# A change to a kernel

A Trainium2 kernel in raw Bass. Each change is traced through the code before it is run; then its result is given, and at the end why.

## The inputs

The reference program's inputs, by name, type and shape:

~~~text
x: float32 [8, 512, 512]
ctx_1024: float32 [8, 77, 512]
mask_SxS2_bk1: bool [512, 77]
mask_BxS2_bf0: bool [8, 77]
L0_attn_W_in: float32 [2048, 512]
L0_attn_W_conv: float32 [1024, 1, 4]
L0_attn_b_conv: float32 [1024]
L0_attn_W_xproj: float32 [64, 1024]
L0_attn_W_dt: float32 [1024, 32]
L0_attn_b_dt: float32 [1024]
L0_attn_A_log: float32 [1024, 16]
L0_attn_D: float32 [1024]
L0_attn_W_out: float32 [512, 1024]
L0_xattn_Wq: float32 [512, 512]
L0_xattn_bq: float32 [512]
L0_xattn_Wk: float32 [512, 512]
L0_xattn_bk: float32 [512]
L0_xattn_Wv: float32 [512, 512]
L0_xattn_bv: float32 [512]
L0_xattn_Wo: float32 [512, 512]
L0_xattn_bo: float32 [512]
L0_ffn_W_r: float32 [512, 512]
L0_ffn_W_k: float32 [512, 512]
L0_ffn_W_v: float32 [512, 512]
L0_ffn_mu_r: float32 [512]
L0_ffn_mu_k: float32 [512]
~~~

## The kernel

This version passes the check below. Parts that the changes do not touch are left out, as marked.

~~~python
import concourse.bass as bass
from concourse import mybir
from contextlib import ExitStack
FP32 = mybir.dt.float32
U8 = mybir.dt.uint8
ALU = mybir.AluOpType
ACT = mybir.ActivationFunctionType
AX = mybir.AxisListType
P = 128
EPS = 1e-5
def mamba_pass(nc, x, x_t, c_dram, w_u, w_res, w_conv, b_conv, w_x, w_dt, a_log, d_skip, w_out, ident_d, x1):
    NB, T, DM = x.shape
    DI = w_u.shape[2]
    NS = a_log.shape[2]
    KT = DM // P
    ND = DI // P
    TT = T // P
    TAPS = w_conv.shape[2]
    TP = TAPS - 1
    DTR = 32
    B0, C0 = DTR + 1, DTR + 1 + NS
    NU = NS // 2
    NC = NU // 2
    H = P // 2
# ... lines 25 to 30 stand in the diff
    MERGES = 3
    SUMS = (4, 5, 7)
    FREED_BY_MERGE = {0: 0, 1: 0, 2: 1, 3: 1, 6: 2}
    NEEDS_MERGE = {4: 1, 5: 1, 7: 2}
    NSUM = len(SUMS)
    BANK_A, BANK_B = 6, 7
    ctx = ExitStack()
    with ctx:
        def sb(name, shape, dt=FP32):
            return ctx.enter_context(nc.sbuf_tensor("mamba_" + name, shape, dt))
        def sem(name):
            return ctx.enter_context(nc.semaphore(name))
        wu = [sb(f"wu{i}", [P, KT, P]) for i in range(2)]
        wres = [sb(f"wres{i}", [P, KT, P]) for i in range(2)]
        wout = sb("wout", [P, ND, DM])
        wx = sb("wx", [P, ND, P])
        wdt = sb("wdt", [P, ND, P])
        wcv = sb("wcv", [P, ND, TAPS])
        bcv = sb("bcv", [P, ND])
        a_neg = sb("a_neg", [P, ND, NS])
        dsk = sb("dsk", [P, ND])
        ident = sb("ident", [P, P])
        eye2 = sb("eye2", [P, H])
        small = sb("small", [P, 8])
        eps, tick, rstd = small[:, 0:1], small[:, 1:2], small[:, 4:4 + TT]
        xt = [sb(f"xt{i}", [P, KT, T]) for i in range(2)]
        u = [sb(f"u{i}", [P, ND, T]) for i in range(2)]
        gate = [sb(f"gate{i}", [P, T]) for i in range(2)]
        delta = sb("delta", [P, ND, T])
        diag_b = sb("diag_b", [P, NU, TT, H, 2])
# ... lines 61 to 67 left out
        xres = sb("xres", [P, TT, DM])
        st6 = sb("st6", [P, TT, 6])
        mv = sb("mv", [P, TT, 2])
# ... lines 71 to 80 left out
        taps = sem("taps")
        u_ready = sem("u_ready")
        x_proj = sem("x_proj")
        xdbl_ready = sem("xdbl_ready")
        bt_proj = sem("bt_proj")
        bcol_ready = sem("bcol_ready")
        diag_ready = sem("diag_ready")
        c_stored = sem("c_stored")
        c_loaded = [sem(f"c_loaded{p}") for p in range(NC)]
        dt_proj = sem("dt_proj")
        delta_ready = sem("delta_ready")
        r_proj = sem("r_proj")
        r_taken = sem("r_taken")
        v_ready = sem("v_ready")
        vt_proj = sem("vt_proj")
        vt_ready = sem("vt_ready")
        da_ready = sem("da_ready")
        dbu_ready = sem("dbu_ready")
        scanned = sem("scanned")
        c_done = sem("c_done")
        merged = [sem(f"merged{p}") for p in range(MERGES)]
        summed = sem("summed")
        yt_ready = sem("yt_ready")
        y_back = sem("y_back")
        y_taken = sem("y_taken")
        yg_ready = sem("yg_ready")
        x_loaded = sem("x_loaded")
        o1_proj, o2_proj = sem("o1_proj"), sem("o2_proj")
        z1_done, z2_done = sem("z1_done"), sem("z2_done")
# ... lines 110 to 115 stand in the diff
        rest_loads = [(wx[:], w_x), (wdt[:], w_dt.rearrange("d p q -> p d q")), (dsk[:], d_skip), (wout[:], w_out)]
        def in_blocks(row):
            return row.rearrange("p (i b t) -> p i b t", i=2, b=TT)
        def y_bank(g):
            return 4 + g % 2
        def dt_bank(b, d):
            if d >= EARLY:
                return y_bank(d)
            if b == 0:
                return d
            return (BANK_A, BANK_B, y_bank(5), y_bank(4))[d]
        block = ctx.enter_context(nc.Block())
        @block.sync
        def _(sp):
            def load_wu(n):
                if n >= 2:
                    sp.wait_ge(u_proj, n - 1)
                j = n % ND
                sp.dma_start(wu[n % 2][:], w_u[:, :, j * P:(j + 1) * P]).then_inc(wu_loaded[n % 2], 16)
            def load_wres(g):
                if g >= 2:
                    sp.wait_ge(r_proj, g - 1)
                sp.dma_start(wres[g % 2][:], w_res[g % ND]).then_inc(wres_loaded[g % 2], 16)
            def load_xt(b):
                if b >= 2:
                    sp.wait_ge(r_proj, (b - 1) * ND)
                sp.dma_start(xt[b % 2][:], x_t[b]).then_inc(xt_loaded[b % 2], 16)
            def store_c(b):
                sp.wait_ge(xdbl_ready, b + 1)
# ... lines 145 to 148 left out
            def load_c(b, p):
                if b >= 1:
                    sp.wait_ge(c_done, (b * ND - 1) * NU + 2 * p + 2)
# ... lines 152 to 156 left out
            def store(b, tb):
                sp.wait_ge(normed, b * TT + tb + 1)
                sp.dma_start(x1[b, tb * P:(tb + 1) * P, :], xres[:, tb, :]).then_inc(stored, 16)
            def load_x(b):
                if b >= 1:
                    sp.wait_ge(stored, 16 * TT * b)
                for tb in range(TT):
                    sp.dma_start(xres[:, tb, :], x[b, tb * P:(tb + 1) * P, :]).then_inc(x_loaded, 16)
            for dst, src in first_loads:
                sp.dma_start(dst[:], src).then_inc(w_loaded, 16)
            load_wu(0)
            load_xt(0)
            load_wu(1)
            for dst, src in rest_loads:
                sp.dma_start(dst, src).then_inc(w_rest_loaded, 16)
            for g in range(2):
                load_wres(g)
            load_xt(1)
            for n in range(2, ND):
                load_wu(n)
            store_c(0)
            for p in range(NC):
                load_c(0, p)
            for n in range(ND, ND + 2):
                load_wu(n)
            for b in range(NB):
                feeds = b + 1 < NB
                for d in range(ND):
                    g = b * ND + d
                    n = (b + 1) * ND + 2 * d
                    if d == ND - 1 and feeds:
                        load_c(b + 1, 0)
                    if feeds and d < 4:
# ... lines 190 to 203 stand in the diff
                    if d == ND - 1 and feeds:
                        for p in range(1, NC):
                            load_c(b + 1, p)
            for tb in range(TT):
                store(NB - 1, tb)
            sp.wait_ge(stored, 16 * TT * NB)
        @block.tensor
        def _(pe):
            def u_product(n, bank, kts):
                b, j = n // ND, n % ND
                if kts[0] == 0:
                    pe.wait_ge(xt_loaded[b % 2], 16 * (b // 2 + 1))
                    pe.wait_ge(wu_loaded[n % 2], 16 * (n // 2 + 1))
                    if b == 0:
                        if j >= 4:
                            pe.wait_ge(taps, TP * (n - 3))
                    elif j > 0:
                        pe.wait_ge(taps, TP * n)
                    elif b >= 2:
                        pe.wait_ge(z1_done, (b - 2) * TT + 3)
                for kt in kts:
                    m = nc.tensor.matmul(ps[:, bank, :], wu[n % 2][:, kt, :], xt[b % 2][:, kt, :], start=(kt == 0),
                                         stop=(kt == KT - 1))
                if kts[-1] == KT - 1:
                    m.then_inc(u_proj, 1)
            def x_product(b, js):
                if js[0] == 0:
                    pe.wait_ge(taps, TP * (b * ND + ND))
                for j in js:
                    pe.wait_ge(u_ready, b * ND + j + 1)
                    m = nc.tensor.matmul(ps[:, BANK_A, :], wx[:, j, :], u[b % 2][:, j, :], start=(j == 0),
                                         stop=(j == ND - 1))
                if js[-1] == ND - 1:
                    m.then_inc(x_proj, 1)
            def b_columns(b):
                pe.wait_ge(xdbl_ready, b + 1)
                for tb in range(TT):
                    for i in range(2):
                        t0 = (i * TT + tb) * H
                        m = nc.tensor.matmul(ps[i * H:(i + 1) * H, BANK_A, tb * P:tb * P + NS], xdbl[:, t0:t0 + H],
                                             ident[:, B0:B0 + NS], start=True, stop=True, tile_position=(0, i * H))
                m.then_inc(bt_proj, 1)
            def dt_product(b, d):
                if d >= EARLY:
                    if d == 4:
# ... lines 249 to 256 stand in the diff
                    elif d == 1:
                        pe.wait_ge(r_taken, (b - 1) * ND + 6)
                    elif d == 2:
                        pe.wait_ge(vt_ready, (b - 1) * ND + 7)
                    else:
                        pe.wait_ge(y_taken, (b - 1) * ND + 5)
                nc.tensor.matmul(ps[:, dt_bank(b, d), :], wdt[:, d, :], xdbl[:], start=True,
                                 stop=True).then_inc(dt_proj, 1)
            def res_product(g, kts):
                b, d = g // ND, g % ND
                if kts[0] == 0:
                    pe.wait_ge(wres_loaded[g % 2], 16 * (g // 2 + 1))
                    if d == 0:
                        if b >= 1:
                            pe.wait_ge(z1_done, b * TT)
                    elif d == 6 and b + 1 < NB:
                        pe.wait_ge(delta_ready, (b + 1) * ND + 2)
                    elif d == 7:
                        pe.wait_ge(z1_done, b * TT + 2)
                    else:
                        pe.wait_ge(r_taken, g)
                for kt in kts:
                    m = nc.tensor.matmul(ps[:, BANK_B, :], wres[g % 2][:, kt, :], xt[b % 2][:, kt, :], start=(kt == 0),
                                         stop=(kt == KT - 1))
                if kts[-1] == KT - 1:
                    m.then_inc(r_proj, 1)
            def v_transposes(g):
# ... lines 284 to 293 stand in the diff
                for tb in range(TT):
                    m = nc.tensor.transpose(ps[:, y_bank(g - 1), tb * P:(tb + 1) * P],
                                            v[:, tb].rearrange("p i t -> p (i t)"), ident[:])
                m.then_inc(vt_proj, 1)
            def b_products(q):
                g, k = q // NU, q % NU
                s = q % 2
                if k == 0:
                    pe.wait_ge(vt_ready, g + 1)
                if g % ND == 0:
                    pe.wait_ge(diag_ready, (g // ND) * NU + k + 1)
                if q >= 2:
                    pe.wait_ge(scanned, q - 1)
                for tb in range(TT):
                    for i in range(2):
                        m = nc.tensor.matmul(ps[:, 2 * s + i, tb * P:(tb + 1) * P],
                                             v_t[g % 2][i * H:(i + 1) * H, tb * P:(tb + 1) * P],
                                             diag_b[i * H:(i + 1) * H, k, tb].rearrange("p t n -> p (t n)"),
                                             start=True, stop=True, tile_position=(i * H, 0))
                m.then_inc(dbu_ready, 1)
            def state_sum(g, k):
                b, d = g // ND, g % ND
                if k == SUMS[0]:
                    if g + 1 < NG:
# ... lines 318 to 327 stand in the diff
                r = (g * NU + k) % NR
                for i in range(2):
                    for tb in range(TT):
                        m = nc.tensor.matmul(ps[:, y_bank(g), tb * P:(tb + 1) * P],
                                             ring[:, r, i, tb * P:(tb + 1) * P], ident[:], is_transpose=True,
                                             start=(k == SUMS[0] and i == 0 and tb == 0),
                                             stop=(k == SUMS[-1] and i == 1 and tb == TT - 1), skip_group_check=True)
                m.then_inc(summed, 1)
            def y_transposes(g):
                pe.wait_ge(yt_ready, g + 1)
                for tb in range(TT):
                    m = nc.tensor.transpose(ps[:, y_bank(g), tb * P:(tb + 1) * P], y_t[:, tb * P:(tb + 1) * P],
                                            ident[:])
                m.then_inc(y_back, 1)
            def out_first(b, tb, ds):
                bank = BANK_A if tb % 2 == 0 else BANK_B
                if ds[0] == 0:
                    if tb == 0:
                        if b + 1 < NB:
                            pe.wait_ge(delta_ready, (b + 1) * ND + 1)
                        else:
                            pe.wait_ge(z1_done, (b - 1) * TT + 3)
                    elif tb == 2:
                        pe.wait_ge(z1_done, b * TT + 1)
                    else:
                        pe.wait_ge(r_taken, b * ND + 7 + tb // 2)
                for d in ds:
                    pe.wait_ge(yg_ready, b * ND + d + 1)
                    m = nc.tensor.matmul(ps[:, bank, :], u[b % 2][:, d, tb * P:(tb + 1) * P], wout[:, d, :],
                                         start=(d == 0), stop=(d == MOST[tb] - 1))
                if ds[-1] == MOST[tb] - 1:
                    m.then_inc(o1_proj, 1)
            def out_second(b, tb, bank):
                for d in range(MOST[tb], ND):
                    pe.wait_ge(yg_ready, b * ND + d + 1)
                    m = nc.tensor.matmul(ps[:, bank, :], u[b % 2][:, d, tb * P:(tb + 1) * P], wout[:, d, :],
                                         start=(d == MOST[tb]), stop=(d == ND - 1))
                m.then_inc(o2_proj, 1)
            def step(b, d, k):
                g = b * ND + d
                q = g * NU + k
                feeds, back = b + 1 < NB, b >= 1
                if q + 1 < TOTAL:
# ... lines 371 to 376 left out
                if feeds and d < 4:
                    n = (b + 1) * ND + 2 * d
                    if k < 2:
                        u_product(n, BANK_A, [2 * k, 2 * k + 1])
                    if k in (4, 5):
                        u_product(n + 1, BANK_A, [2 * k - 8, 2 * k - 7])
                if k == 2:
                    res_product(g, [0, 1])
                if k == (6 if d < 5 else 4):
                    res_product(g, [2, 3])
                if feeds and d == 4:
                    if k in (1, 2):
                        x_product(b + 1, [2 * k - 2, 2 * k - 1])
                    if k in (4, 5):
                        x_product(b + 1, [2 * k - 4, 2 * k - 3])
                    if k == 7:
                        b_columns(b + 1)
                if d >= MOST[0] + 1:
                    tb = 2 * (d - MOST[0] - 1)
                    if k < 2:
                        out_first(b, tb, [2 * k, 2 * k + 1] if tb else [[0, 1], [2]][k])
                    if k in (4, 5):
                        out_first(b, tb, [k if tb else k - 1])
                    if k == 6:
                        out_first(b, tb + 1, [0, 1, 2])
                    if k == 7:
                        out_first(b, tb + 1, list(range(3, MOST[tb + 1])))
                if k == 4 and g >= 1:
                    y_transposes(g - 1)
# ... lines 406 to 412 stand in the diff
                        dt_product(b + 1, e)
                if back and (d, k) == (0, 7):
                    pe.wait_ge(vt_ready, g + 2)
                    out_second(b - 1, 0, y_bank(g))
# ... lines 417 to 428 stand in the diff
            pe.wait_ge(w_rest_loaded, 16 * len(rest_loads))
            x_product(0, range(ND))
            pe.wait_ge(xdbl_ready, 1)
            for d in range(EARLY):
                dt_product(0, d)
            b_columns(0)
            v_transposes(0)
            pe.wait_ge(delta_ready, EARLY)
            b_products(0)
            for b in range(NB):
                for d in range(ND):
                    for k in range(NU):
                        step(b, d, k)
            for k in SUMS:
                state_sum(NG - 1, k)
            y_transposes(NG - 1)
            for tb in range(TT):
                out_second(NB - 1, tb, tb)
        @block.scalar
        def _(act):
            def exp_tables():
                nc.scalar.preload_act_table_set("natural_log_exp_and_others")
            def last_tap(n, bank):
                b, j = n // ND, n % ND
                act.wait_ge(u_proj, n + 1)
                if b >= 2:
# ... lines 455 to 460 stand in the diff
            def silu_u(n):
                b, j = n // ND, n % ND
                act.wait_ge(taps, TP * (n + 1))
                nc.scalar.activation(u[b % 2][:, j, :], u[b % 2][:, j, :], ACT.Silu).then_inc(u_ready, 1)
            def take_xdbl(b):
                act.wait_ge(x_proj, b + 1)
                if b >= 1:
                    act.wait_ge(c_stored, 16 * b)
                nc.scalar.activation(xdbl[:], ps[:, BANK_A, :], ACT.Identity,
                                     bias=ident[:, DTR:DTR + 1]).then_inc(xdbl_ready, 1)
            def softplus(b, d):
                act.wait_ge(dt_proj, b * ND + d + 1)
                nc.scalar.activation(delta[:, d, :], ps[:, dt_bank(b, d), :], ACT.Softplus).then_inc(delta_ready, 1)
            def take_vt(g):
                act.wait_ge(vt_proj, g + 1)
                nc.scalar.copy(v_t[g % 2][:], ps[:, y_bank(g - 1), :]).then_inc(vt_ready, 1)
            def decay(q):
                g, k = q // NU, q % NU
                d = g % ND
                if k == 0:
                    act.wait_ge(delta_ready, g + 1)
                if q >= NR:
                    g0, k0 = (q - NR) // NU, (q - NR) % NU
                    if k0 in SUMS:
                        act.wait_ge(summed, g0 * NSUM + SUMS.index(k0) + 1)
                    else:
                        act.wait_ge(merged[FREED_BY_MERGE[k0]], 16 * (g0 + 1))
                for i in range(2):
                    a = nc.scalar.activation(ring[:, q % NR, i, :], delta[:, d, :], ACT.Exp,
                                             scale=a_neg[:, d, 2 * k + i:2 * k + i + 1])
                a.then_inc(da_ready, 1)
            def take_res(g):
                act.wait_ge(r_proj, g + 1)
                if g >= 2:
                    act.wait_ge(yg_ready, g - 1)
                nc.scalar.activation(gate[g % 2][:], ps[:, BANK_B, :], ACT.Silu).then_inc(r_taken, 1)
            def take_yt(g):
                act.wait_ge(summed, (g + 1) * NSUM)
                if g >= 1:
                    act.wait_ge(y_back, g)
                nc.scalar.copy(y_t[:], ps[:, y_bank(g), :]).then_inc(yt_ready, 1)
            def rstd_of(b, tb):
                i = b * (TT // 2) + tb // 2
                act.wait_ge(stats, 2 * (b * TT + tb + 2))
                nc.scalar.activation(rstd[:, tb:tb + 2], mv[:, tb:tb + 2, 1], ACT.Ln, bias=eps[:]).then_inc(rstd_ln, 1)
                act.wait_ge(rstd_ln, i + 1)
                nc.scalar.activation(rstd[:, tb:tb + 2], rstd[:, tb:tb + 2], ACT.Exp, scale=-0.5
                                     ).then_inc(rstd_ready, 1)
            def step(b, d, k):
                g = b * ND + d
                q = g * NU + k
                feeds, back = b + 1 < NB, b >= 1
                n = (b + 1) * ND + 2 * d
# ... lines 514 to 527 stand in the diff
                    if feeds and d == 4:
                        silu_u(n - 1)
                        exp_tables()
                if k == 5:
                    if g + 1 < NG:
                        take_vt(g + 1)
                    if d >= 5:
                        take_res(g)
                        exp_tables()
                if k == 6 and feeds:
                    if d < 4:
# ... lines 539 to 544 stand in the diff
                        silu_u(n - 1)
                    if feeds and d < 4:
                        silu_u(n)
                    if d == 2:
                        for e in (4, 5):
                            softplus(b, e)
                    exp_tables()
                if k == 7 and d == 5 and feeds:
# ... lines 553 to 560 stand in the diff
            for j in range(ND):
                last_tap(j, j % 4)
                if j >= 1:
                    silu_u(j - 1)
            silu_u(ND - 1)
            take_xdbl(0)
            for d in range(EARLY):
                softplus(0, d)
            take_vt(0)
            exp_tables()
            for q in range(AHEAD):
                decay(q)
            for b in range(NB):
                for d in range(ND):
                    for k in range(NU):
                        step(b, d, k)
# ... lines 577 to 582 stand in the diff
                b, j = n // ND, n % ND
                lag = c + 1
                if c == 0:
                    dve.wait_ge(tap_last, n + 1)
                else:
                    dve.wait_ge(taps, n * TP + c)
                nc.vector.scalar_tensor_tensor(u[b % 2][:, j, lag:], ps[:, bank, 0:T - lag],
                                               wcv[:, j, TP - lag:TAPS - lag], u[b % 2][:, j, lag:],
                                               ALU.mult, ALU.add).then_inc(taps, 1)
            def take_bcol(b):
                dve.wait_ge(bt_proj, b + 1)
                nc.vector.tensor_copy(b_col[:], ps[:, BANK_A, :].rearrange("p (a c) -> p a c", a=TT)[:, :, 0:NS]
                                      ).then_inc(bcol_ready, 1)
            def make_diag(b, k):
                dve.wait_ge(bcol_ready, b + 1)
                nc.vector.tensor_tensor(diag_b[:, k], eye2[:].unsqueeze(1).unsqueeze(3).broadcast_to([P, TT, H, 2]),
                                        b_col[:, :, 2 * k:2 * k + 2].unsqueeze(2).broadcast_to([P, TT, H, 2]),
                                        ALU.mult).then_inc(diag_ready, 1)
            def scan(q):
                s = q % 2
                dve.wait_ge(dbu_ready, q + 1)
                dve.wait_ge(da_ready, q + 1)
                both = ps[:, 2 * s:2 * s + 2, :].rearrange("p a t -> p (a t)")
                r = q % NR
                for i in range(2):
                    m = nc.vector.tensor_tensor_scan(ring[:, r, i, :], ring[:, r, i, :], both[:, bass.ds(i, T, 2)],
                                                     0.0, ALU.mult, ALU.add)
                m.then_inc(scanned, 1)
            def take_y(g):
                b, d = g // ND, g % ND
                dve.wait_ge(y_back, g + 1)
                nc.vector.scalar_tensor_tensor(u[b % 2][:, d, :], u[b % 2][:, d, :], dsk[:, d:d + 1],
                                               ps[:, y_bank(g), :], ALU.mult, ALU.add).then_inc(y_taken, 1)
            def add_first(b, tb):
                if tb == 0:
                    dve.wait_ge(x_loaded, 16 * TT * (b + 1))
                dve.wait_ge(o1_proj, b * TT + tb + 1)
                nc.vector.tensor_tensor(xres[:, tb, :], ps[:, BANK_A if tb % 2 == 0 else BANK_B, :], xres[:, tb, :],
                                        ALU.add).then_inc(z1_done, 1)
            def add_second(b, tb, bank):
                n = b * TT + tb
                dve.wait_ge(o2_proj, n + 1)
                dve.wait_ge(z1_done, n + 1)
                nc.vector.tensor_tensor(xres[:, tb, :], ps[:, bank, :], xres[:, tb, :], ALU.add).then_inc(z2_done, 1)
                dve.wait_ge(z2_done, n + 1)
                nc.vector.bn_stats(st6[:, tb, :], xres[:, tb, :]).then_inc(stats, 1)
# ... lines 629 to 638 stand in the diff
                feeds, back = b + 1 < NB, b >= 1
                n = (b + 1) * ND + 2 * d
                scan(q)
                if k == 5 and g >= 1:
                    take_y(g - 1)
                if feeds and d < 4:
                    if k == 2:
                        conv_tap(n, BANK_A, 0)
                        conv_tap(n, BANK_A, 1)
                    if k == 3:
                        conv_tap(n, BANK_A, 2)
                    if k == 6:
                        conv_tap(n + 1, BANK_A, 0)
                    if k == 7:
                        conv_tap(n + 1, BANK_A, 1)
                        conv_tap(n + 1, BANK_A, 2)
                if feeds and d == 5 and k == 0:
                    take_bcol(b + 1)
                if feeds and d == ND - 1:
                    make_diag(b + 1, k)
                if back and d == 0 and k == 0:
                    add_first(b - 1, 3)
                if back and (d, k) == (1, 0):
# ... lines 662 to 674 stand in the diff
                    add_first(b, 1)
                if d == 7 and k == 6:
                    add_first(b, 2)
            dve.wait_ge(a_exp, 1)
            nc.vector.tensor_scalar(a_neg[:], a_neg[:], -1.0, None, ALU.mult).then_inc(consts, 1)
            nc.vector.memset(eps[:], EPS).then_inc(consts, 1)
            for i in range(2):
                nc.vector.tensor_copy(eye2[i * H:(i + 1) * H, :], ident[i * H:(i + 1) * H, i * H:(i + 1) * H]
                                      ).then_inc(consts, 1)
            dve.wait_ge(consts, 4)
            for j in range(ND):
                for c in range(TP):
                    conv_tap(j, j % 4, c)
            dve.wait_ge(w_rest_loaded, 16 * len(rest_loads))
            take_bcol(0)
            for k in range(NU):
                make_diag(0, k)
            for b in range(NB):
                for d in range(ND):
                    for k in range(NU):
                        step(b, d, k)
            add_first(NB - 1, TT - 1)
# ... lines 697 to 704 stand in the diff
                b, d = g // ND, g % ND
                pool.wait_ge(delta_ready, g + 1)
                pool.wait_ge(u_ready, g + 1)
                if g >= 1:
                    pool.wait_ge(vt_proj, g)
                nc.gpsimd.tensor_tensor(v[:].rearrange("p b i t -> p i b t"), in_blocks(delta[:, d, :]),
                                        in_blocks(u[b % 2][:, d, :]), ALU.mult).then_inc(v_ready, 1)
            def times_c(q):
                g, k = q // NU, q % NU
                if g % ND == 0 and k % 2 == 0:
                    pool.wait_ge(c_loaded[k // 2], 16 * (g // ND + 1))
                pool.wait_ge(scanned, q + 1)
                nc.gpsimd.tensor_tensor(ring[:, q % NR], ring[:, q % NR], c_row[:, 2 * k:2 * k + 2, :],
                                        ALU.mult).then_inc(c_done, 1)
            def merge(g, p):
                r0, r2, r4, r6 = ((g * NU + k) % NR for k in (0, 2, 4, 6))
                if p == 0:
                    pool.wait_ge(c_done, g * NU + 4)
                    dst, src = ring[:, r2:r2 + 2], ring[:, r0:r0 + 2]
                elif p == 1:
                    pool.wait_ge(c_done, g * NU + 6)
                    pool.wait_ge(merged[0], 16 * (g + 1))
                    dst, src = ring[:, r4:r4 + 2], ring[:, r2:r2 + 2]
                else:
                    pool.wait_ge(c_done, g * NU + 8)
                    dst, src = ring[:, r6 + 1], ring[:, r6]
                nc.gpsimd.dma_start(dst, src, accum_op=ALU.add).then_inc(merged[p], 16)
            def gate_y(g):
                b, d = g // ND, g % ND
                pool.wait_ge(y_taken, g + 1)
                pool.wait_ge(r_taken, g + 1)
                nc.gpsimd.tensor_tensor(u[b % 2][:, d, :], gate[g % 2][:], u[b % 2][:, d, :],
                                        ALU.mult).then_inc(yg_ready, 1)
            pool.wait_ge(consts, 4)
            make_v(0)
            for g in range(NG):
                for k in range(NU):
# ... lines 742 to 745 left out
                    times_c(g * NU + k)
# ... lines 747 to 749 left out
def cross_attention_ffn_pass(nc, x1, ctx_t, attn_mask, pad_mask, wq, wk, wv, wo, bq, bk, bv, bo,
                             wr, wkf, wvf, mu_r, mu_k, ident_d, out):
    NB, T, DM = x1.shape
    NK = ctx_t.shape[2] // NB
    KT = DM // P
    TT = T // P
# ... lines 756 to 777 left out
    with ctx:
        def sb(name, shape, dt=FP32):
            return ctx.enter_context(nc.sbuf_tensor("xf_" + name, shape, dt))
        def sem(name):
            return ctx.enter_context(nc.semaphore("xf_" + name))
# ... lines 783 to 809 left out
        st6, mv, rstd = sb("st6", [P, TT, 6]), sb("mv", [P, TT, 2]), sb("rstd", [P, TT])
# ... lines 811 to 1013 left out
        def _(act):
            act.wait_ge(kv_loaded, 16 * len(kv_loads))
            act.wait_ge(zeroed, 2)
            for half in range(NB // KB):
                for j in range(KT):
                    act.wait_ge(a_filled, half * KT + j + 1)
                    for i in range(HB):
                        r0 = i * DK
                        s = nc.scalar.activation(
                            kbd[r0:r0 + DK, half * KB:(half + 1) * KB, j, i * NK:(i + 1) * NK],
                            ps[r0:r0 + DK, j, 0:KB * NK].rearrange("p (b n) -> p b n", b=KB),
                            ACT.Identity, bias=bk_s[r0:r0 + DK, j:j + 1])
# ... lines 1026 to 1033 left out
            def front_q(b):
                a = front_a(b)
                for j in range(KT):
                    act.wait_ge(a_filled, a + (KT + j + 1))
                    nc.scalar.activation(qt[:, j, :], ps[:, j, :], ACT.Identity,
                                         bias=bq_s[:, j:j + 1]).then_inc(a_taken, 1)
            def rstd_of(stats, n, var, dst, ln_done, done, b):
                act.wait_ge(stats, b * n + n)
                nc.scalar.activation(dst[:], var[:, :, 1], ACT.Ln, bias=eps[:]).then_inc(ln_done, 1)
                act.wait_ge(ln_done, b + 1)
                nc.scalar.activation(dst[:], dst[:], ACT.Exp, scale=-0.5).then_inc(done, 1)
# ... lines 1045 to 1048 left out
            def scale_x2(a, dst, mu):
                for kt in range(KT):
                    act.wait_ge(a_taken, a + (kt + 1))
                    nc.scalar.activation(dst[:, kt, :], x2t[:, kt, 1:], ACT.Copy,
                                         scale=mu[:, kt:kt + 1]).then_inc(scaled, 1)
# ... lines 1054 to 1062 left out
            def rstd_ffn(b):
                rstd_of(z3_stats, 2 * TT, gmv, grstd, rstd3_ln, rstd3, b)
# ... lines 1065 to 1082 left out
            def row(b, par):
                first = isinstance(b, int) and b == 0
                front_x(b)
                if not first:
                    rstd_of(z2_stats, 2 * TT, mv, rstd, rstd2_ln, rstd2, b - 1)
# ... lines 1088 to 1108 left out
            rstd_of(z2_stats, 2 * TT, mv, rstd, rstd2_ln, rstd2, NB - 1)
# ... lines 1110 to 1118 left out
        def _(dve):
# ... lines 1120 to 1125 left out
            nc.vector.tensor_scalar(am[:], am_u[:], MASKED, None, ALU.mult).then_inc(consts, 1)
            nc.vector.tensor_scalar(pm[:], pm_u[:], MASKED, None, ALU.mult).then_inc(consts, 1)
            nc.vector.tensor_scalar(omr[:], mur[:], -1.0, 1.0, ALU.mult, ALU.add).then_inc(consts, 1)
            nc.vector.tensor_scalar(omk[:], muk[:], -1.0, 1.0, ALU.mult, ALU.add).then_inc(consts, 1)
# ... lines 1130 to 1132 left out
            def mix(b, which):
                dst, om = ((xk, omk), (xr, omr))[which]
                for kt in range(KT):
                    dve.wait_ge(scaled, b * (2 * KT) + (which * KT + kt + 1))
                    nc.vector.scalar_tensor_tensor(dst[:, kt, :], x2t[:, kt, 0:T], om[:, kt:kt + 1], dst[:, kt, :],
                                                   ALU.mult, ALU.add).then_inc(mixed, 1)
            def shares_of(b, tb):
# ... lines 1140 to 1144 left out
                nc.vector.tensor_tensor(total[:, tb], total[:, tb], live[:, tb], ALU.mult).then_inc(shares, 1)
                dve.wait_ge(shares, n + 3)
                nc.vector.reciprocal(total[:, tb], total[:, tb]).then_inc(shares, 1)
            def softmax(b, first):
# ... lines 1149 to 1152 left out
                for tb in range(TT):
                    for j in range(KT):
                        dve.wait_ge(v_filled, v + (tb * KT + j + 1))
                        nc.vector.scalar_tensor_tensor(
# ... lines 1157 to 1159 left out
                            ALU.mult, ALU.add).then_inc(v_taken, 1)
# ... lines 1161 to 1169 left out
            def norms(b, par, stats_mv, rs, ready, done):
                dve.wait_ge(ready, b + 1)
                for tb in range(TT):
                    nc.vector.tensor_scalar(xn[par][:, tb, :], xn[par][:, tb, :], stats_mv[:, tb, 0:1],
                                            rs[:, tb:tb + 1], ALU.subtract, ALU.mult).then_inc(done, 1)
            def ffn_out(b, a, v, par):
                dve.wait_ge(a_taken, a + FFN)
                for tb in range(TT):
                    dve.wait_ge(v_filled, v + (tb + 1))
                    nc.vector.tensor_tensor(r_s[:, tb, :], r_s[:, tb, :], ps[:, 4 + tb, :], ALU.mult
# ... lines 1180 to 1188 left out
            def attention_out(b, par):
                v = out_v(b)
                for tb in range(TT):
# ... lines 1192 to 1200 left out
                    nc.vector.bn_aggr(mv[:, tb, :], st6[:, tb, :]).then_inc(z2_stats, 1)
            def row(b, par):
                first = isinstance(b, int) and b == 0
                if not first:
                    norms(b - 1, 1 - par, mv, rstd, rstd2, normed2)
# ... lines 1206 to 1212 left out
            norms(NB - 1, last, mv, rstd, rstd2, normed2)
# ... lines 1214 to 1218 left out
        def _(pool):
# ... lines 1220 to 1228 left out
            def softmax(b):
                def centre(tb):
                    pool.wait_ge(topped, b * TT + tb + 1)
                    nc.gpsimd.tensor_tensor(pr[:, tb], pr[:, tb], top[:, tb].unsqueeze(2).broadcast_to([P, NH, NK]),
                                            ALU.subtract).then_inc(centred, 1)
                def weigh(tb):
                    pool.wait_ge(shares, (b * TT + tb) * 4 + 4)
                    nc.gpsimd.tensor_tensor(pr[:, tb], pr[:, tb], total[:, tb].unsqueeze(2).broadcast_to([P, NH, NK]),
                                            ALU.mult).then_inc(probs, 1)
# ... lines 1238 to 1242 left out
            def squares(b, a):
                for j in range(KT):
                    pool.wait_ge(a_taken, a + (KT + j + 1))
                    nc.gpsimd.tensor_tensor(kf[:, j, :], kf[:, j, :], kf[:, j, :], ALU.mult).then_inc(squared, 1)
# ... lines 1247 to 1313 left out
~~~

## The check

Each version is built for the chip and then run in the instruction-level simulator with its race detector on. The run must end, and the outputs must be finite and agree with the reference within bounds. A version can fail by a data race, a semaphore race, a deadlock, NaN or inf, wrong values, a read of memory that it has not written, or a refusal by the build. The simulator fills memory that was never written with NaN and refuses most reads of bytes that still belong to an earlier tile.

## Change 1, to the kernel above

~~~diff
--- before.py
+++ after.py
@@ -25,6 +25,7 @@
     NG = NB * ND
     TOTAL = NG * NU
     AHEAD = 3
+    DECAYS = ((3,), (), (4,), (5,), (6,), (7, 8), (9,), (10,))
     EARLY = 4
     MOST = (5, 5, 6, 6)
     NR = 10
@@ -110,6 +111,7 @@
         stats = sem("stats")
         rstd_ln = sem("rstd_ln")
         rstd_ready = sem("rstd_ready")
+        shifted = sem("shifted")
         normed = sem("normed")
         stored = sem("stored")
         first_loads = [(ident, ident_d), (wcv, w_conv), (bcv, b_conv), (a_neg, a_log)]
@@ -190,14 +192,14 @@
                         for m in (n + 2, n + 3):
                             if m < NG:
                                 load_wu(m)
-                    if b >= 1 and d in (2, 3):
-                        for tb in (2 * d - 4, 2 * d - 3):
+                    if b >= 1 and d in (2, 4):
+                        for tb in (d - 2, d - 1):
                             store(b - 1, tb)
                     if g + 2 < NG:
                         load_wres(g + 2)
                     if d == ND - 1 and b + 2 < NB:
                         load_xt(b + 2)
-                    if d == 4:
+                    if d == 5:
                         load_x(b)
                     if d == 4 and feeds:
                         store_c(b + 1)
@@ -249,8 +251,10 @@
                         pe.wait_ge(vt_ready, b * ND + 4)
                     elif d == 5:
                         pe.wait_ge(y_taken, b * ND + 2)
+                    elif d == 6:
+                        pe.wait_ge(y_taken, b * ND + 3)
                     else:
-                        pe.wait_ge(delta_ready, b * ND + d - 1)
+                        pe.wait_ge(vt_ready, b * ND + 5)
                 elif b >= 1:
                     if d == 0:
                         pe.wait_ge(bcol_ready, b + 1)
@@ -284,10 +288,10 @@
                 b, d = g // ND, g % ND
                 if g >= 3:
                     pe.wait_ge(y_taken, g - 2)
-                if b >= 1 and d in (2, 3):
-                    pe.wait_ge(z2_done, (b - 1) * TT + 2 * d - 2)
-                if d == 4:
-                    pe.wait_ge(delta_ready, b * ND + 8)
+                if b >= 1 and d in (2, 3, 4):
+                    pe.wait_ge(z2_done, (b - 1) * TT + d)
+                if d in (4, 5):
+                    pe.wait_ge(delta_ready, b * ND + d + 2)
                 if d == 7 and b + 1 < NB:
                     pe.wait_ge(delta_ready, (b + 1) * ND + 4)
                 pe.wait_ge(v_ready, g + 1)
@@ -318,10 +322,12 @@
                         pe.wait_ge(vt_ready, g + 2)
                     else:
                         pe.wait_ge(y_taken, g - 1)
-                    if d < 2 and b >= 1:
-                        pe.wait_ge(z2_done, (b - 1) * TT + 2 * d + 1)
+                    if d == 0 and b >= 1:
+                        pe.wait_ge(z2_done, (b - 1) * TT + 1)
                     elif d == 2:
-                        pe.wait_ge(delta_ready, b * ND + 7)
+                        pe.wait_ge(delta_ready, b * ND + 5)
+                    elif d == 3:
+                        pe.wait_ge(delta_ready, b * ND + 8)
                     elif d == 5 and b + 1 < NB:
                         pe.wait_ge(delta_ready, (b + 1) * ND + 3)
                 pe.wait_ge(merged[NEEDS_MERGE[k]], 16 * (g + 1))
@@ -406,7 +412,7 @@
                 if d == 2 and k == 6:
                     for e in (4, 5):
                         dt_product(b, e)
-                if d == 3 and k < 2:
+                if d == 4 and k < 2:
                     dt_product(b, 6 + k)
                 if feeds and d == 5 and k in (5, 6, 7):
                     for e in {5: [0], 6: [1, 2], 7: [3]}[k]:
@@ -417,12 +423,13 @@
                 if back and (d, k) == (1, 0):
                     pe.wait_ge(y_taken, g - 1)
                     out_second(b - 1, 1, y_bank(g))
-                if back and (d, k) == (1, 6):
-                    pe.wait_ge(vt_ready, g + 2)
+                if back and (d, k) == (2, 0):
+                    pe.wait_ge(y_taken, g - 1)
                     out_second(b - 1, 2, y_bank(g))
-                if back and (d, k) == (1, 7):
-                    pe.wait_ge(y_taken, g)
-                    out_second(b - 1, 3, y_bank(g - 1))
+                if back and (d, k) == (3, 0):
+                    pe.wait_ge(y_taken, g - 1)
+                    pe.wait_ge(delta_ready, b * ND + 6)
+                    out_second(b - 1, 3, y_bank(g))
             pe.wait_ge(w_loaded, 16 * len(first_loads))
             for j in range(ND):
                 u_product(j, j % 4, range(KT))
@@ -455,6 +462,8 @@
                     if j == 0:
                         act.wait_ge(o1_proj, (b - 1) * TT)
                     elif j == MOST[0]:
+                        act.wait_ge(o2_proj, (b - 2) * TT + 2)
+                    elif j == MOST[2]:
                         act.wait_ge(o2_proj, (b - 1) * TT)
                 nc.scalar.activation(u[b % 2][:, j, :], ps[:, bank, :], ACT.Identity, bias=bcv[:, j:j + 1],
                                      scale=wcv[:, j, TP:TAPS]).then_inc(tap_last, 1)
@@ -514,14 +523,12 @@
                 if k == 2:
                     if feeds and d < 4:
                         last_tap(n, BANK_A)
-                    if d == 3:
+                    if d == 4:
                         for e in (6, 7):
                             softplus(b, e)
                         exp_tables()
-                    if back and d == 2:
-                        rstd_of(b - 1, 2)
-                if k == 3 and back and d == 1:
-                    rstd_of(b - 1, 0)
+                if k == 3 and back and d in (1, 3):
+                    rstd_of(b - 1, d - 1)
                 if k == 4:
                     if g >= 1:
                         take_yt(g - 1)
@@ -539,6 +546,9 @@
                         last_tap(n + 1, BANK_A)
                     if d == 4:
                         take_xdbl(b + 1)
+                if k == 6 and back and d in (1, 3):
+                    for tb in (d - 1, d):
+                        norm(b - 1, tb)
                 if k == 7 and d < 5:
                     take_res(g)
                     if feeds and 1 <= d < 4:
@@ -553,8 +563,13 @@
                     for e in range(EARLY):
                         softplus(b + 1, e)
                     exp_tables()
-                if q + AHEAD < TOTAL:
-                    decay(q + AHEAD)
+                for ahead in DECAYS[k]:
+                    if g * NU + ahead < TOTAL:
+                        decay(g * NU + ahead)
+            def norm(b, tb):
+                act.wait_ge(shifted, b * (TT // 2) + tb // 2 + 1)
+                nc.scalar.activation(xres[:, tb, :], xres[:, tb, :], ACT.Identity, bias=mv[:, tb, 0:1],
+                                     scale=rstd[:, tb:tb + 1]).then_inc(normed, 1)
             act.wait_ge(w_loaded, 16 * len(first_loads))
             nc.scalar.activation(a_neg[:], a_neg[:], ACT.Exp).then_inc(a_exp, 1)
             act.wait_ge(consts, 4)
@@ -577,6 +592,8 @@
             take_yt(NG - 1)
             for tb in range(0, TT, 2):
                 rstd_of(NB - 1, tb)
+                for e in (tb, tb + 1):
+                    norm(NB - 1, e)
         @block.vector
         def _(dve):
             def conv_tap(n, bank, c):
@@ -629,10 +646,11 @@
                 dve.wait_ge(stats, 2 * n + 1)
                 nc.vector.tensor_copy(tick[:], eps[:])
                 nc.vector.bn_aggr(mv[:, tb, :], st6[:, tb, :]).then_inc(stats, 1)
-            def norm(b, tb):
-                dve.wait_ge(rstd_ready, b * (TT // 2) + tb // 2 + 1)
-                nc.vector.tensor_scalar(xres[:, tb, :], xres[:, tb, :], mv[:, tb, 0:1], rstd[:, tb:tb + 1],
-                                        ALU.subtract, ALU.mult).then_inc(normed, 1)
+            def shift_of(b, tb):
+                i = b * (TT // 2) + tb // 2
+                dve.wait_ge(rstd_ready, i + 1)
+                nc.vector.scalar_tensor_tensor(mv[:, tb:tb + 2, 0], mv[:, tb:tb + 2, 0], -1.0, rstd[:, tb:tb + 2],
+                                               ALU.mult, ALU.mult).then_inc(shifted, 1)
             def step(b, d, k):
                 g = b * ND + d
                 q = g * NU + k
@@ -662,13 +680,12 @@
                     add_second(b - 1, 0, y_bank(g - 1))
                 if back and (d, k) == (1, 1):
                     add_second(b - 1, 1, y_bank(g))
-                if back and (d, k) == (1, 7):
+                if back and (d, k) == (2, 1):
                     add_second(b - 1, 2, y_bank(g))
-                if back and (d, k) == (2, 0):
+                if back and (d, k) == (3, 1):
                     add_second(b - 1, 3, y_bank(g))
-                if back and (d, k) in ((1, 5), (2, 4)):
-                    for tb in (2 * d - 2, 2 * d - 1):
-                        norm(b - 1, tb)
+                if back and (d, k) in ((1, 5), (3, 5)):
+                    shift_of(b - 1, d - 1)
                 if d == 6 and k == 6:
                     add_first(b, 0)
                 if d == 7 and k == 0:
@@ -697,8 +714,8 @@
             take_y(NG - 1)
             for tb in range(TT):
                 add_second(NB - 1, tb, tb)
-            for tb in range(TT):
-                norm(NB - 1, tb)
+            for tb in range(0, TT, 2):
+                shift_of(NB - 1, tb)
         @block.gpsimd
         def _(pool):
             def make_v(g):
~~~

### Trace

1. The hunks in order.
- `DECAYS` replaces the one-decay-per-step lookahead on ACT (ring slots, `da_ready`).
- New semaphore `shifted`.
- SP stores move to d in (2, 4), `load_x` to d 5 (`xres`, `normed`, `stored`).
- `dt_product` 6 and 7 get new waits and move from d 3 to d 4 (banks 4, 5).
- `v_transposes` and `state_sum` get new `z2_done` and `delta_ready` thresholds.
- `out_second` for tb 2 and 3 moves to (2,0) and (3,0).
- `last_tap` splits its `o2_proj` wait at j 5 and j 6 (`u`).
- ACT moves softplus 6/7 to (4,2), second `rstd_of` to (3,3), and gains `norm`.
- DVE loses `norm`, gains `shift_of` (`mv`, `rstd`), and moves `add_second` 2 and 3.
- The tails change to match.

2. Decays. The `x_proj`-independent sizes used are ND = 8, NU = 8, TT = 4, which the loops fix through `MOST`, `NEEDS_MERGE` and `store`. Does every q get exactly one decay, in order? Prologue: 0, 1, 2. Step g emits 8g+3 through 8g+10; step g+1 starts at 8g+11. The last group is cut by `< TOTAL`. No gap and no repeat.

3. Could a later decay starve a scan? `scan` at k 4, 5, 6, 7 needs decays issued at ACT k 2, 3, 4, 5, so the lead is at least two steps. PE at step j waits at most for the scan of step j-1, and ACT at step j for PE of step j; the chain goes back to ACT j-3. No cycle. Slot reuse is tested inside `decay`: q = 8g+6 reuses 8(g-1)+4 and waits `summed`; 8g+8 reuses k0 = 6 and waits `merged[2]`; 8g+10 reuses k0 = 0 of g and waits `merged[0]`. Each is issued at or after its former place.

4. Bank 4, in order through a middle batch. `out_second(b-1, 2, y_bank(g))` at (2,0) waits `y_taken` 8b+1, so the read of y(0) is over. `add_second` reads it at DVE (2,1). `v_transposes(3)` writes bank 4 after `z2_done` (b-1)*4+3. `take_vt(3)` gives `vt_ready` 8b+4, which dt 4 at (2,6) awaits. `state_sum(2)` waits `delta_ready` 8b+5, the end of softplus 4. y(2) is taken with `y_taken` 8b+3, which dt 6 at (4,0) awaits. `v_transposes(5)` waits `delta_ready` 8b+7, softplus 6. Every handover is ordered.

5. Bank 5. `out_second` 1 at (1,0) is followed by `v_transposes(2)` with `z2_done` threshold +2, then `state_sum(1)` after `vt_ready` 8b+3. dt 5 waits `y_taken` 8b+2. `out_second` 3 at (3,0) waits `delta_ready` 8b+6, softplus 5. `v_transposes(4)` waits `z2_done` +4 and `delta_ready` +6. dt 7 waits `vt_ready` 8b+5, and `state_sum(3)` waits `delta_ready` 8b+8. The removed `z2_done` wait of `state_sum(1)` guarded a tb 2 result that no longer lies there.

6. Does `state_sum(3)` wait on work queued behind it? The calls of `state_sum` and `v_transposes` in the PE step are among the left-out lines 371 to 376, ahead of dt products. dt 7 is issued at (4,1), so a `state_sum(3)` at k 0 or 1 would hang. The printed old code bounds this: `state_sum(2)` waited for softplus 6, which ACT issued at (3,2) behind `last_tap(n, BANK_A)`. That tap needs `u_product(n, BANK_A, [2, 3])`, issued at PE (3,1) after the left-out lines. With the old version running to its end, the first sum stands at k 2 or later. At (4,2) dt 6 and dt 7 are already issued, and softplus at ACT (4,2) has no `last_tap` ahead of it, since d is 4. The suspicion closes.

7. `v_transposes` has the same test: `v_transposes(3)` at step 2 needs DVE (2,1), which needs PE (2,0) only. Formerly `v_transposes(2)` at step 1 needed the `out_second` issued at (1,0), so its place is after k 0. `v_transposes(4)` at step 3 needs `out_second` 3 of (3,0), equally covered.

8. `xdbl` life: dt 6 and 7 now read it until (4,1). `take_xdbl(b+1)` overwrites it at ACT (4,6), after the softplus calls at (4,2) whose `dt_proj` waits cover those reads. For `delta`, decay of (6,0) is issued at (5,5), after softplus 6 at (4,2).

9. `u` reuse. For batch b' ≥ 2, `last_tap` at j 5 waits `o2_proj` (b'-2)*4+2: tb 0 and 1 of batch b'-2, the only ones reading column 5 there, as `MOST` is (5, 5, 6, 6). At j 6 it waits (b'-1)*4, all four. That tap runs at ACT (3,2) and PE issues tb 3 at (3,0), which needs earlier steps only.

10. Normalisation arithmetic. The old result is (x - mean)*rstd. `shift_of` turns the mean into (mean * -1.0)*rstd in place, and `norm` gives rstd*x + that. The Trainium skill's ScalarE page states that an activation computes func(scale*in + bias), scale and bias allowed as per-partition pointers. Both operands are [P, 1] FP32. `shift_of` operands are all [P, 2] in SBUF starting at partition 0.

11. Ordering of that chain. `rstd_of` waits `stats` 2*(4b+tb+2), which covers both `bn_aggr` writes. `shift_of` waits `rstd_ready` i+1, and that carries the `mv` writes and the Ln read with it. `norm` waits `shifted` i+1, so its reads of `mv`, of `rstd` from its own engine and of `xres` are all behind a semaphore. Calls: (1,3), (1,5), (1,6) for tb 0 and 1, and (3,3), (3,5), (3,6) for 2 and 3; stats for tb 3 come at DVE (3,1). ACT (3,6) waits DVE (3,5), whose scan needs ACT (3,3). No cycle.

12. Next batch's overwrite of `mv` or `xres`? `load_x(b)` waits `stored` 64b, meaning all four stores, each behind `normed`. `add_first(b, 0)` waits `x_loaded` 64(b+1), and `bn_aggr` follows it on DVE. SP at d 4 waits `normed` from ACT (3,6); `load_x` at d 5 follows `store_c`, and its first consumer is DVE (6,6). Both counters are awaited only at full totals, so mixed DMA completions do not mislead.

13. Tail. DVE runs all `add_second`, then `shift_of` 0 and 2; ACT runs `rstd_of` 0, `norm` 0 and 1, `rstd_of` 2, `norm` 2 and 3. `shifted` reaches 2*NB, `normed` 4*NB. `norm` is defined in the ACT function before the loop calls `step`.

14. Weighing. No fault stands. The riskiest new access is dt 7's write of bank 5 with the sum of y(3) after it; `pe.wait_ge(vt_ready, b * ND + 5)` and `pe.wait_ge(delta_ready, b * ND + 8)` close it. The residual doubt is the left-out PE lines, bounded in step 6. The forecast is that the run ends with agreeing outputs.

Verdict before the run: it passes the check (chance of passing: 87 in 100).

### Result

The version passed the check.

## Why change 1 passed

A near version deadlocked:

~~~text
DeadlockException: Deadlock detected!
simulate(): machine quiescent with 42 timeline(s) still parked — deadlock:
  core 0 I-10075: parked on SemWait { wait: SyncWait { sync_type: semaphore, id: 145, ant_name: Some("o2_proj"), wait_mode: sem_ge_imm, wait_value: Some(4), wait_reg: None }, receive_overhead_ns: 8 }
  core 0 I-12899: parked on SemWait { wait: SyncWait { sync_type: semaphore, id: 111, ant_name: Some("tap_last"), wait_mode: sem_ge_imm, wait_value: Some(22), wait_reg: None }, receive_overhead_ns: 7 }
[cut]
~~~

From that version to this one:

~~~diff
--- before.py
+++ after.py
@@ -463,4 +463,6 @@
                         act.wait_ge(o1_proj, (b - 1) * TT)
                     elif j == MOST[0]:
+                        act.wait_ge(o2_proj, (b - 2) * TT + 2)
+                    elif j == MOST[2]:
                         act.wait_ge(o2_proj, (b - 1) * TT)
                 nc.scalar.activation(u[b % 2][:, j, :], ps[:, bank, :], ACT.Identity, bias=bcv[:, j:j + 1],
~~~

The weakest place is the reuse of `u` by ACT. `out_second(b - 1, 3, y_bank(g))` is issued at PE (3,0), and only after it does `o2_proj` reach `(b - 1) * TT` as counted in `last_tap`.

The near version asked for that full count at column 5, that is `j == MOST[0]`. For batch 2 this is n = 21, tapped at ACT (2,6) of batch 1, with the parked `o2_proj` wait of 4. PE (3,0) first waits `pe.wait_ge(delta_ready, b * ND + 6)`, 14 here, which softplus 5 supplies at ACT (2,7), behind the parked tap. That is a cycle in the code. The other printed wait, `tap_last` 22, is DVE's `conv_tap` for n = 21 behind the same tap.

Now column 5 waits `(b - 2) * TT + 2`, 2 here. That is enough, because `out_second` starts at `MOST[tb]`: only tb 0 and 1 read column 5, while tb 2 and 3 start at 6. The `out_first` reads are covered by `o1_proj` at j 0. Columns 6 and 7 keep the full wait, at `MOST[2]`, tapped from ACT (3,2) on, after PE (3,0). Before the change, the full wait at column 5 was harmless because tb 3 was issued at (1,7). The rule is from the code.

On a chip. No chip run of this version is shown, and a pass in the simulator leaves that open.

The trace in hindsight. The forecast was right. Step 9 decided it: it ties column 5 to tb 0 and 1 and runs the j 6 wait against PE (3,0). It does not run the j 5 wait at ACT (2,6) for progress, where the near version stuck.

Step 3 is false in "the chain goes back to ACT j-3": PE (3,0) waits `delta_ready` `b * ND + 6`, supplied at ACT (2,7), one step back, and DVE k 6 waits `tap_last` from ACT k 6.

The calls of `state_sum` and `v_transposes` stand in left-out lines, and steps 6 and 7 inferred their places from the waits of the old version; the pass settles in the simulator that these do not hang.

To carry over. When a producer moves to a later step, take each wait on its count, find the step where that wait is issued, and check that the producer does not itself need something queued behind it. Where the wait is too late, check which columns each counted read really touches.
